# A change to a kernel

A Trainium2 kernel in raw Bass. Each change is traced through the code before it is run; then its result is given, and at the end why.

## The inputs

From the reference program:

~~~python
kernel_name = 'mk_rec_standalone_d1_rec_r8_4e0ca1'
~~~

The reference program's inputs, by name, type and shape:

~~~text
r_x: int32 [32, 2048]
L0_rec_emb_v: float32 [12500, 64]
L0_rec_at_w: float32 [64, 64]
L0_rec_at_b: float32 [64]
L0_rec_at_h: float32 [64, 1]
L0_rec_p: float32 [64, 1]
L0_rec_w0: float32 []
L0_rec_w1: float32 [12500, 1]
~~~

## The kernel

This version passes the check below.

~~~python
import itertools
from contextlib import ExitStack
import concourse.bass as bass
from concourse import mybir
FIELDS, BATCH, EMB, HID, VOCAB = 32, 2048, 64, 64, 12500
QUARTERS = 4
NB = BATCH // QUARTERS
NM = NB // QUARTERS
FILL_M = 4
FILLS = NM // FILL_M
GROUP = FILL_M * QUARTERS
TILES = 2 * FILL_M
GATHERS = 2 * TILES
STEPS = FIELDS // 4
ROUNDS = 2 * STEPS
COLS = GROUP * FIELDS
ORDER = [(s, g) for s in range(STEPS) for g in range(2)]
FIRST_ORDER = [(s, g) for g in range(2) for s in range(STEPS // 2)] + ORDER[ROUNDS // 2:]
TURN_BEFORE, LATE_TURN = 6, 12
LATE_FILLS = (1, 2)
LOOP_BEFORE = 2
SCORED_AFTER = {5: (-1, (6, 7)), 11: (0, (0, 1, 2)), 15: (0, (3, 4, 5))}
LAST_STEPS = (6, 7)
X_SLOTS, H_SLOTS, Z_SLOTS = 4, 8, 3
RAW_SLOT = 5
HALF_FIELDS = FIELDS // 2
ROW = EMB + 1
EMB_AT, W1_AT = (1, 0), (0, EMB)
JOINT = EMB + 2
RUN = VOCAB // 128 // 4 * 4
PIECES = 4
PIECE = RUN // PIECES
MAIN = 128 * RUN
TAIL_RUN = 4
PLAIN_FILLS = 1
TAIL = (VOCAB - MAIN) // TAIL_RUN
GROUP_AFTER = (0, 3, 7, 10)
LANES, IN_FLIGHT, HELD_FILLS = 4, 3, 4
def segments(s):
    low = 2 * s + 1
    return [(2 * s, low, FIELDS, 0), (HALF_FIELDS + 2 * s, 0, low, HALF_FIELDS)]
def turn_before(t):
    return LATE_TURN if isinstance(t, int) and t in LATE_FILLS else TURN_BEFORE
def z_slot(t, r):
    return (r if r < turn_before(t) else r + 1) % Z_SLOTS
TURN_SLOT = TURN_BEFORE % Z_SLOTS
def z_before(t, r):
    if r == 2:
        return -3
    if r < 2:
        return r - 2
    return r - 2 if turn_before(t) <= r < turn_before(t) + 2 else r - 3
def afm_kernel(nc, r_x, emb_v, at_w, at_b, at_h, p, w0, w1, out):
    fp32, bf16 = mybir.dt.float32, mybir.dt.bfloat16
    int32, uint32 = mybir.dt.int32, mybir.dt.uint32
    ALU = mybir.AluOpType
    ACT = mybir.ActivationFunctionType
    AX = mybir.AxisListType
    table = nc.dram_tensor("table", (VOCAB, JOINT), fp32, kind="Internal").ap()
    ctx = ExitStack()
    with ctx:
        def sb(name, shape, dt=fp32):
            return ctx.enter_context(nc.sbuf_tensor(name, shape, dt))
        def ps(name, shape):
            return ctx.enter_context(nc.psum_tensor(name, shape, fp32))
        def sem(name):
            return ctx.enter_context(nc.semaphore(name))
        w_sb = sb("w_sb", [128, HID])
        bias = sb("bias", [128, 1])
        hcol = sb("hcol", [128, 1])
        pcol = sb("pcol", [128, 1])
        pmask = sb("pmask", [128, 2])
        w0_sb = sb("w0_sb", [QUARTERS, 1])
        ident = sb("ident", [128, 128])
        score_w = sb("score_w", [128, STEPS, FIELDS])
        zeros = sb("zeros", [128, COLS], bf16)
        upper = sb("upper", [128, FIELDS])
        jrow_i = sb("jrow_i", [128, FIELDS], int32)
        prow_i = sb("prow_i", [128, 1], int32)
        step_i = sb("step_i", [128, STEPS, FIELDS // STEPS, STEPS], int32)
        own_step = sb("own_step", [128, STEPS, FIELDS])
        bits_i = sb("bits_i", [128, 4], int32)
        row_i = sb("row_i", [128, 1])
        row_q = sb("row_q", [128, 1])
        first_half = sb("first_half", [128, 1])
        upper_first = sb("upper_first", [128, FIELDS])
        lower_last = sb("lower_last", [128, HALF_FIELDS])
        pick_Q = sb("pick_Q", [128, QUARTERS])
        pick = sb("pick", [128, 2 * QUARTERS - 1])
        idx_raw = sb("idx_raw", [128, NB], int32)
        idx = sb("idx", [128, NB], uint32)
        joint_idx = sb("joint_idx", [128, NB], uint32)
        raw_w1 = sb("raw_w1", [128, RUN])
        joined = sb("joined", [128, RUN, JOINT])
        tail = sb("tail", [TAIL, TAIL_RUN, JOINT])
        tail_w1 = sb("tail_w1", [TAIL, TAIL_RUN])
        rows = [sb(f"rows{i}", [128, TILES, 2, ROW]) for i in range(2)]
        V = [sb(f"V{i}", [128, 2 * GROUP, FIELDS]) for i in range(2)]
        pV = sb("pV", [128, 2 * GROUP, 2, 2, FIELDS // 2])
        X = sb("X", [128, X_SLOTS, 2, 2 * COLS])
        H = sb("H", [128, H_SLOTS, 2, 2 * COLS])
        raw = H[:, RAW_SLOT:H_SLOTS, :, :].rearrange("p s h c -> p (s h c)").rearrange("p (r e) -> p r e", e=EMB)
        gram = [sb(f"gram{i}", [128, GROUP, FIELDS]) for i in range(2)]
        gram_last = sb("gram_last", [128, GROUP, HALF_FIELDS])
        prod = sb("prod", [128, GROUP, FIELDS])
        idx_wrap, idx_sum = [z[:, :, :].rearrange("p b j -> p (b j)") for z in (gram[0], prod)]
        part = sb("part", [128, FILLS * GROUP])
        w1_all = sb("w1_all", [128, QUARTERS, NM])
        y_sb = sb("y_sb", [QUARTERS, QUARTERS, NM])
        warm = sb("warm", [QUARTERS, 1])
        Z = ps("Z", [128, Z_SLOTS, 2, COLS])
        SG = [ps(f"SG{i}", [128, GROUP, FIELDS]) for i in range(2)]
        logit = Z[0:QUARTERS, 0:2, :, 0:NM].rearrange("a s h m -> a (s h) m")
        idx_loaded = sem("idx_loaded")
        idx_chain = sem("idx_chain")
        idx_ready = sem("idx_ready")
        w1_loaded = sem("w1_loaded")
        raw_loaded = [sem(f"raw_loaded{k}") for k in range(PIECES)]
        rows_joined = [sem(f"rows_joined{k}") for k in range(PIECES)]
        tail_loaded = sem("tail_loaded")
        w1_joined = sem("w1_joined")
        table_stored = sem("table_stored")
        w_loaded = sem("w_loaded")
        h_loaded = sem("h_loaded")
        p_loaded = sem("p_loaded")
        bias_loaded = sem("bias_loaded")
        w0_loaded = sem("w0_loaded")
        zeros_ready = sem("zeros_ready")
        iotas_ready = sem("iotas_ready")
        mask_chain = sem("mask_chain")
        consts_ready = sem("consts_ready")
        pmask_ready = sem("pmask_ready")
        score_w_cleared = sem("score_w_cleared")
        ident_cleared = sem("ident_cleared")
        ident_ready = sem("ident_ready")
        w1_first = sem("w1_first")
        rows_landed = [sem(f"rows_landed{lane}") for lane in range(LANES)]
        first_turned = sem("first_turned")
        first_v = sem("first_v")
        rows_gathered = [sem(f"rows_gathered{i}") for i in range(2)]
        rows_turned = sem("rows_turned")
        w1_kept = sem("w1_kept")
        v_ready = sem("v_ready")
        pv_ready = sem("pv_ready")
        x_ready = sem("x_ready")
        z_ready = sem("z_ready")
        hid_ready = sem("hid_ready")
        scored = sem("scored")
        gram_ready = sem("gram_ready")
        gram_halves = sem("gram_halves")
        gram_masked = sem("gram_masked")
        prod_ready = sem("prod_ready")
        part_ready = sem("part_ready")
        sigmoid_loaded = sem("sigmoid_loaded")
        logit_ready = sem("logit_ready")
        y_ready = sem("y_ready")
        y_stored = sem("y_stored")
        block = ctx.enter_context(nc.Block())
        def over_fills(eng, fill):
            fill(0, 0, True, False)
            fill(1, 1, False, False)
            fill(2, 0, False, False)
            with eng.Fori(3, FILLS - 2, 2) as t:
                fill(t, 1, False, False)
                fill(t + 1, 0, False, False)
            fill(FILLS - 1, (FILLS - 1) % 2, False, True)
        def gathered(t, parity):
            return 16 * GATHERS // 2 * (t - parity - HELD_FILLS + 2)
        def landed(gathers):
            return 16 * gathers // LANES
        def piece(dram, k):
            return dram[0:MAIN, :].rearrange("(p r) k -> p r k", p=128)[:, k * PIECE:(k + 1) * PIECE, :]
        def last_rows(dram):
            return dram[MAIN:VOCAB, :].rearrange("(p r) k -> p r k", r=TAIL_RUN)
        def load_idx(eng, q):
            eng.dma_start(idx_raw[q * FIELDS:(q + 1) * FIELDS, :], r_x[:, q * NB:(q + 1) * NB]).then_inc(idx_loaded, 16)
        def load_piece(eng, k):
            eng.dma_start(raw[:, k * PIECE:(k + 1) * PIECE, :], piece(emb_v, k)).then_inc(raw_loaded[k], 16)
        def store_piece(eng, k):
            eng.dma_start(piece(table, k), joined[:, k * PIECE:(k + 1) * PIECE, :]).then_inc(table_stored, 16)
        @block.sync
        def _(sp):
            for q in range(QUARTERS // 2):
                load_idx(sp, q)
            for k in range(PIECES):
                load_piece(sp, k)
            sp.dma_start(tail[:, :, 1:1 + EMB], last_rows(emb_v)).then_inc(tail_loaded, 16)
            sp.wait_ge(w1_joined, 4)
            for k in range(PIECES):
                sp.wait_ge(rows_joined[k], 1)
                store_piece(sp, k)
            sp.wait_ge(tail_loaded, 16)
            sp.dma_start(last_rows(table), tail[:, :, :]).then_inc(table_stored, 16)
            sp.wait_ge(y_ready, 1)
            sp.dma_start(out.rearrange("(q a m) o -> a q (m o)", q=QUARTERS, a=QUARTERS), y_sb[:, :, :]).then_inc(y_stored, 16)
            sp.wait_ge(y_stored, 16)
        @block.gpsimd
        def _(pool):
            nc.gpsimd.iota(prow_i[:, :], pattern=[[0, 1]], base=0, channel_multiplier=1)
            nc.gpsimd.iota(step_i[:, :, :, :], pattern=[[1, STEPS], [0, FIELDS // STEPS], [-1, STEPS]], base=0,
                           channel_multiplier=0)
            nc.gpsimd.iota(jrow_i[:, :], pattern=[[1, FIELDS]], base=0, channel_multiplier=0).then_inc(iotas_ready, 1)
            nc.gpsimd.memset(ident[:, :], 0.0).then_inc(ident_cleared, 1)
            pool.wait_ge(ident_cleared, 1)
            nc.gpsimd.affine_select(out=ident[:, :], in_=ident[:, :], compare_op=ALU.not_equal, fill=1.0, base=0,
                                    pattern=[[-1, 128]], channel_multiplier=1).then_inc(ident_ready, 1)
            flat = table.rearrange("v (k o) -> (v k) o", o=1)
            def gather(t, paced=False):
                joint, held = t >= PLAIN_FILLS, t < HELD_FILLS
                source, at_rows = (flat, joint_idx) if joint else (emb_v, idx)
                for g in range(2):
                    for m in range(FILL_M):
                        if paced and g == 0 and m == 0:
                            pool.wait_ge(gram_ready, t - 1)
                        elif paced and m % 2 == 0:
                            pool.wait_ge(z_ready, ROUNDS * (t - 2) + GROUP_AFTER[2 * g + m // 2])
                        for half in range(2):
                            n = GATHERS * t + 2 * (FILL_M * g + m) + half
                            if held and n >= IN_FLIGHT:
                                pool.wait_ge(rows_landed[(n - IN_FLIGHT) % LANES], 16 * ((n - IN_FLIGHT) // LANES + 1))
                            col = (2 * half + g) * NM + t * FILL_M + m
                            c0, c1 = (0, ROW) if joint else (EMB_AT[half], EMB_AT[half] + EMB)
                            arrived = rows_landed[n % LANES] if held else rows_gathered[t % 2]
                            pool.indirect_dma_start(out=rows[t % 2][:, g * FILL_M + m, half, c0:c1], out_offset=None,
                                                    in_=source,
                                                    in_offset=bass.IndirectOffsetOnAxis(ap=at_rows[:, col:col + 1], axis=0)
                                                    ).then_inc(arrived, 16)
            plain_w1 = [(Q, n) for n in range(PLAIN_FILLS * FILL_M) for Q in range(QUARTERS)]
            def gather_w1(Q, n):
                at = bass.IndirectOffsetOnAxis(ap=idx[:, Q * NM + n:Q * NM + n + 1], axis=0)
                pool.indirect_dma_start(out=w1_all[:, Q, n:n + 1], out_offset=None, in_=w1, in_offset=at
                                        ).then_inc(w1_first, 16)
            pool.wait_ge(idx_ready, 1)
            gather(0)
            pool.wait_ge(idx_ready, 4)
            pool.wait_ge(table_stored, 16 * (PIECES + 1))
            gather(1)
            pool.wait_ge(first_turned, 2)
            gather(2)
            for t in range(3, FILLS):
                pool.wait_ge(rows_turned, t - 2)
                pool.wait_ge(w1_kept, 2 * (t - 1 - PLAIN_FILLS))
                gather(t, paced=True)
            for Q, n in plain_w1:
                gather_w1(Q, n)
        @block.vector
        def _(dve):
            nc.vector.memset(zeros[:, :], 0.0).then_inc(zeros_ready, 1)
            dve.wait_ge(idx_loaded, 16 * QUARTERS)
            for k, (m0, m1) in enumerate(((0, FILL_M), (FILL_M, NM))):
                raws, wrap, total, ok = [z[:, :].rearrange("p (a m) -> p a m", a=QUARTERS)[:, :, m0:m1]
                                         for z in (idx_raw, idx_wrap, idx_sum, idx)]
                nc.vector.tensor_scalar(wrap, raws, 0.0, float(VOCAB), ALU.is_lt, ALU.mult).then_inc(idx_chain, 1)
                dve.wait_ge(idx_chain, 2 * k + 1)
                nc.vector.tensor_tensor(total, raws, wrap, ALU.add).then_inc(idx_chain, 1)
                dve.wait_ge(idx_chain, 2 * k + 2)
                nc.vector.tensor_scalar(ok, total, 0.0, float(VOCAB - 1), ALU.max, ALU.min).then_inc(idx_ready, 1)
            dve.wait_ge(idx_ready, 2)
            for half in range(2):
                cols = slice(half * 2 * NM, (half + 1) * 2 * NM)
                nc.vector.tensor_scalar(joint_idx[:, cols], idx[:, cols], float(JOINT), float(half), ALU.mult, ALU.add
                                        ).then_inc(idx_ready, 1)
            dve.wait_ge(w1_loaded, 32)
            for c in (0, 1 + EMB):
                nc.vector.tensor_copy(joined[:, :, c], raw_w1[:, :]).then_inc(w1_joined, 1)
                nc.vector.tensor_copy(tail[:, :, c], tail_w1[:, :]).then_inc(w1_joined, 1)
            for k in range(PIECES):
                dve.wait_ge(raw_loaded[k], 16)
                r0, r1 = k * PIECE, (k + 1) * PIECE
                nc.vector.tensor_copy(joined[:, r0:r1, 1:1 + EMB], raw[:, r0:r1, :]).then_inc(rows_joined[k], 1)
            nc.vector.memset(score_w[:, :, :], 0.0).then_inc(score_w_cleared, 1)
            nc.vector.memset(pick[:, :], 0.0).then_inc(mask_chain, 1)
            dve.wait_ge(iotas_ready, 1)
            dve.wait_ge(mask_chain, 1)
            nc.vector.memset(pick[:, QUARTERS - 1:QUARTERS], 1.0)
            nc.vector.tensor_scalar(bits_i[:, 0:1], prow_i[:, :], 15, 1, ALU.bitwise_and, ALU.logical_shift_left)
            nc.vector.tensor_scalar(bits_i[:, 1:2], prow_i[:, :], 4, 1, ALU.logical_shift_right, ALU.bitwise_and)
            nc.vector.tensor_scalar(bits_i[:, 2:3], prow_i[:, :], 4, 2, ALU.logical_shift_right, ALU.bitwise_and)
            nc.vector.tensor_scalar(bits_i[:, 3:4], prow_i[:, :], 6, None, ALU.logical_shift_right).then_inc(mask_chain, 1)
            dve.wait_ge(mask_chain, 2)
            nc.vector.tensor_tensor(row_i[:, :], bits_i[:, 0:1], bits_i[:, 1:2], ALU.add)
            nc.vector.tensor_tensor(row_q[:, :], bits_i[:, 2:3], bits_i[:, 3:4], ALU.add).then_inc(mask_chain, 1)
            dve.wait_ge(mask_chain, 3)
            nc.vector.tensor_scalar(upper[:, :], jrow_i[:, :], row_i[:, :], None, ALU.is_gt)
            nc.vector.tensor_scalar(first_half[:, :], row_i[:, :], float(HALF_FIELDS), None, ALU.is_lt)
            nc.vector.tensor_scalar(lower_last[:, :], jrow_i[:, HALF_FIELDS:FIELDS], row_i[:, :], None, ALU.is_lt)
            nc.vector.tensor_scalar(own_step[:, :, :], step_i[:, :, :, :].rearrange("p s a e -> p s (a e)"), 0.0, None,
                                    ALU.is_equal)
            nc.vector.tensor_scalar(pick_Q[:, :], jrow_i[:, 0:QUARTERS], row_q[:, :], None, ALU.is_equal).then_inc(mask_chain, 1)
            nc.vector.memset(pmask[:, :], 0.0).then_inc(mask_chain, 1)
            dve.wait_ge(mask_chain, 4)
            nc.vector.tensor_scalar(upper_first[:, :], upper[:, :], first_half[:, :], None, ALU.mult).then_inc(mask_chain, 1)
            dve.wait_ge(mask_chain, 6)
            dve.wait_ge(p_loaded, 32)
            for half in range(2):
                rng = slice(64 * half, 64 * half + 64)
                last = nc.vector.tensor_copy(pmask[rng, half:half + 1], pcol[rng, :])
            last.then_inc(pmask_ready, 1)
            dve.wait_ge(score_w_cleared, 1)
            dve.wait_ge(h_loaded, 32)
            for half in range(2):
                rng = slice(64 * half, 64 * half + 64)
                own = slice(HALF_FIELDS * half, HALF_FIELDS * half + HALF_FIELDS)
                last = nc.vector.tensor_scalar(score_w[rng, :, own], own_step[rng, :, own], hcol[rng, 0:1], None, ALU.mult)
            last.then_inc(consts_ready, 1)
            def mask_gram(t, parity):
                dve.wait_ge(gram_ready, t + 1)
                nc.vector.tensor_tensor(gram_last[:, :, :], SG[parity][:, :, HALF_FIELDS:FIELDS],
                                        lower_last[:, :].unsqueeze(1).to_broadcast([128, GROUP, HALF_FIELDS]), ALU.mult)
                nc.vector.tensor_tensor(gram[parity][:, :, :], SG[parity][:, :, :],
                                        upper_first[:, :].unsqueeze(1).to_broadcast([128, GROUP, FIELDS]), ALU.mult
                                        ).then_inc(gram_halves, 1)
                dve.wait_ge(gram_halves, t + 1)
                nc.vector.tensor_tensor(gram[parity][:, :, 0:HALF_FIELDS], gram[parity][:, :, 0:HALF_FIELDS],
                                        gram_last[:, :, :], ALU.add).then_inc(gram_masked, 1)
            def weigh(t, parity):
                dve.wait_ge(gram_masked, t + 1)
                dve.wait_ge(scored, STEPS * (t + 1))
                nc.vector.tensor_tensor(prod[:, :, :], SG[parity][:, :, :], gram[parity][:, :, :],
                                        ALU.mult).then_inc(prod_ready, 1)
            def sum_pairs(t):
                dve.wait_ge(prod_ready, t + 1)
                nc.vector.tensor_reduce(part[:, bass.ds(t * GROUP, GROUP)], prod[:, :, :], AX.X, ALU.add
                                        ).then_inc(part_ready, 1)
            def products(t, parity, first, last):
                if not first:
                    dve.wait_ge(v_ready, t)
                for r, (s, g) in enumerate(FIRST_ORDER if first else ORDER):
                    if first and r in (0, STEPS // 2):
                        dve.wait_ge(first_v, g + 1)
                    if r == 8:
                        mask_gram(t, parity)
                    if r == 10 and not first:
                        weigh(t - 1, 1 - parity)
                    if r == 12 and not first:
                        sum_pairs(t - 1)
                    if not first:
                        dve.wait_ge(z_ready, ROUNDS * t + r - 2 * X_SLOTS + 1)
                    elif s >= X_SLOTS:
                        dve.wait_ge(z_ready, FIRST_ORDER.index((s - X_SLOTS, g)) + 1)
                    xs = X[:, s % X_SLOTS, :, g * COLS:(g + 1) * COLS].rearrange("p c (b j) -> p c b j", j=FIELDS)
                    for i, p0, p1, shift in segments(s):
                        shape = [128, 2, GROUP, p1 - p0]
                        b0 = g * GROUP
                        vj = V[parity][:, b0:b0 + GROUP, shift + p0:shift + p1].unsqueeze(1).to_broadcast(shape)
                        vi = V[parity][:, b0:b0 + GROUP, i:i + 2].rearrange("p b c -> p c b")
                        xo = xs[:, :, :, p0:p1]
                        last_one = nc.vector.tensor_tensor(xo, vj, vi.unsqueeze(3).to_broadcast(shape), ALU.mult)
                    last_one.then_inc(x_ready, 1)
            over_fills(dve, products)
            weigh(FILLS - 1, (FILLS - 1) % 2)
            sum_pairs(FILLS - 1)
        @block.scalar
        def _(act):
            def keep_v(t, parity):
                act.wait_ge(rows_turned, t)
                if not (isinstance(t, int) and t == 1):
                    act.wait_ge(x_ready, ROUNDS * (t - 1))
                    act.wait_ge(gram_ready, t - 1)
                nc.scalar.copy(V[parity][:, :, :], Z[:, TURN_SLOT, :, :].rearrange("p g (b f) -> p (g b) f", f=FIELDS)
                               ).then_inc(v_ready, 1)
            def keep_pv(t, parity, half):
                if isinstance(t, int) and t == 0:
                    act.wait_ge(first_v, 2)
                    act.wait_ge(pmask_ready, 1)
                else:
                    act.wait_ge(v_ready, t)
                    act.wait_ge(gram_ready, t)
                nc.scalar.activation(pV[:, :, half, :, :], V[parity][:, :, :].rearrange("p b (i c) -> p b c i", c=2),
                                     ACT.Copy, scale=pmask[:, half:half + 1]).then_inc(pv_ready, 1)
            def keep_w1(t, parity):
                for half in range(2):
                    src = rows[parity][:, :, half, W1_AT[half]].rearrange("p (g m) -> p g m", g=2)
                    nc.scalar.copy(w1_all[:, 2 * half:2 * half + 2, bass.ds(t * FILL_M, FILL_M)], src
                                   ).then_inc(w1_kept, 1)
            for q in range(QUARTERS // 2, QUARTERS):
                load_idx(nc.scalar, q)
            nc.scalar.dma_start(raw_w1[:, :], w1[0:MAIN, :].rearrange("(p r) o -> p (r o)", p=128)).then_inc(w1_loaded, 16)
            for half in range(2):
                lo, hi = half * 64, half * 64 + 64
                nc.scalar.dma_start(w_sb[lo:hi, :], at_w).then_inc(w_loaded, 16)
            for half in range(2):
                lo, hi = half * 64, half * 64 + 64
                nc.scalar.dma_start(bias[lo:hi, :], at_b.rearrange("(h o) -> h o", o=1)).then_inc(bias_loaded, 16)
                nc.scalar.dma_start(pcol[lo:hi, :], p).then_inc(p_loaded, 16)
                nc.scalar.dma_start(hcol[lo:hi, :], at_h).then_inc(h_loaded, 16)
            nc.scalar.dma_start(tail_w1[:, :], w1[MAIN:VOCAB, :].rearrange("(p r) o -> p (r o)", r=TAIL_RUN)).then_inc(w1_loaded, 16)
            nc.scalar.dma_start(w0_sb[:, :], w0.to_broadcast([QUARTERS, 1])).then_inc(w0_loaded, 16)
            act.wait_ge(ident_ready, 1)
            nc.scalar.activation(warm[:, :], ident[0:QUARTERS, 0:1], ACT.Sigmoid).then_inc(sigmoid_loaded, 1)
            def first_keep_v(g):
                act.wait_ge(first_turned, g + 1)
                nc.scalar.copy(V[0][:, g * GROUP:(g + 1) * GROUP, :], SG[1][:, :, :]).then_inc(first_v, 1)
            first_keep_v(0)
            act.wait_ge(bias_loaded, 32)
            def relus(t, parity, first, last):
                for r in range(ROUNDS):
                    if not last and not first:
                        late = turn_before(t) == LATE_TURN
                        if r == turn_before(t):
                            keep_v(t + 1, 1 - parity)
                        if r == (14 if late else 12):
                            keep_pv(t + 1, 1 - parity, 0)
                            keep_w1(t + 1, 1 - parity)
                        if r == (15 if late else 14):
                            keep_pv(t + 1, 1 - parity, 1)
                    if first and r == STEPS // 2:
                        first_keep_v(1)
                        for half in range(2):
                            keep_pv(0, 0, half)
                    act.wait_ge(z_ready, ROUNDS * t + r + 1)
                    s, g = (FIRST_ORDER if first else ORDER)[r]
                    if g == 0 and (not first or s >= H_SLOTS):
                        act.wait_ge(scored, STEPS * t + s - H_SLOTS + 1)
                    nc.scalar.activation(H[:, s % H_SLOTS, :, COLS * g:COLS * g + COLS], Z[:, z_slot(t, r), :, :], ACT.Relu,
                                         bias=bias[:, 0:1]).then_inc(hid_ready, 1)
                if first:
                    keep_v(1, 1)
                    for half in range(2):
                        keep_pv(1, 1, half)
                    keep_w1(1, 1)
            over_fills(act, relus)
            act.wait_ge(w0_loaded, 16)
            act.wait_ge(logit_ready, 1)
            nc.scalar.activation(y_sb[:, :, :], logit,
                                 ACT.Sigmoid, bias=w0_sb[:, 0:1]).then_inc(y_ready, 1)
        @block.tensor
        def _(pe):
            def turn(t, parity):
                if isinstance(t, int) and t < HELD_FILLS:
                    for lane in range(LANES):
                        pe.wait_ge(rows_landed[lane], landed(GATHERS * (t + 1)))
                    pe.nop(nofuse=True)
                else:
                    pe.wait_ge(rows_gathered[parity], gathered(t, parity))
                embs = rows[parity][:, :, :, :].rearrange("p t h k -> p t (h k)")
                for g in range(2):
                    for m in range(FILL_M):
                        last = nc.tensor.transpose(Z[:, TURN_SLOT, g, 128 * m:128 * m + 128],
                                                   embs[:, g * FILL_M + m, 1:1 + 2 * EMB], ident[:, :])
                last.then_inc(rows_turned, 1)
            def first_turn(g):
                for lane in range(LANES):
                    pe.wait_ge(rows_landed[lane], landed(GATHERS // 2 * (g + 1)))
                pe.nop(nofuse=True)
                if g == 1:
                    pe.wait_ge(first_v, 1)
                embs = rows[0][:, :, :, :].rearrange("p t h k -> p t (h k)")
                banked = SG[1][:, :, :].rearrange("p b f -> p (b f)")
                for m in range(FILL_M):
                    last = nc.tensor.transpose(banked[:, 128 * m:128 * m + 128],
                                               embs[:, g * FILL_M + m, 1:1 + 2 * EMB], ident[:, :])
                last.then_inc(first_turned, 1)
            def keep_busy(n):
                for _ in range(n):
                    nc.tensor.matmul(SG[0][0:32, :, :], zeros[:, 0:32], zeros[:, :].rearrange("p (b j) -> p b j", j=FIELDS),
                                     start=True, stop=True)
            def hidden(t, r, first, last):
                pe.wait_ge(x_ready, ROUNDS * t + r + 1)
                if r == turn_before(t) + 2 and not first and not last:
                    pe.wait_ge(v_ready, t + 1)
                elif not first or r >= Z_SLOTS:
                    pe.wait_ge(hid_ready, ROUNDS * t + z_before(t, r) + 1)
                pe.nop(nofuse=True)
                s, g = (FIRST_ORDER if first else ORDER)[r]
                for half in range(2):
                    k = slice(64 * half, 64 * half + 64)
                    for par in range(2):
                        done = nc.tensor.matmul(Z[64 * par:64 * par + 64, z_slot(t, r), half, :], w_sb[k, :],
                                                X[k, s % X_SLOTS, par, COLS * g:COLS * g + COLS], start=True, stop=True)
                done.then_inc(z_ready, 1)
            def scores(t, parity, s):
                order = FIRST_ORDER if isinstance(t, int) and t == 0 else ORDER
                pe.wait_ge(hid_ready, ROUNDS * t + order.index((s, 1)) + 1)
                if s == 0:
                    if isinstance(t, int) and t == 0:
                        pe.wait_ge(consts_ready, 1)
                    pe.wait_ge(gram_masked, t + 1)
                for g in range(2):
                    for half in range(2):
                        at = 32 * (2 * g + half)
                        hid = H[:, s % H_SLOTS, half, g * COLS:(g + 1) * COLS]
                        last = nc.tensor.matmul(SG[parity][at:at + 32, :, :], score_w[:, s, :],
                                                hid.rearrange("p (b j) -> p b j", j=FIELDS),
                                                start=(s == 0), stop=(s == STEPS - 1), skip_group_check=True)
                last.then_inc(scored, 1)
            def grams(t, parity):
                pe.wait_ge(pv_ready, 2 * t + 2)
                if not (isinstance(t, int) and t <= 1):
                    pe.wait_ge(prod_ready, t - 1)
                for b in range(GROUP):
                    for g in range(2):
                        for half in range(2):
                            at = 32 * (2 * g + half)
                            last = nc.tensor.matmul(SG[parity][at:at + 32, b, :],
                                                    pV[:, g * GROUP + b, half, :, :].rearrange("p c i -> p (c i)"),
                                                    V[parity][:, g * GROUP + b, :], start=(b == 0), stop=(b == GROUP - 1),
                                                    skip_group_check=True)
                last.then_inc(gram_ready, 1)
            pe.wait_ge(ident_ready, 1)
            first_turn(0)
            pe.wait_ge(zeros_ready, 1)
            keep_busy(6)
            pe.wait_ge(w_loaded, 32)
            def products(t, parity, first, last, rounds=range(ROUNDS)):
                for r in rounds:
                    if r == turn_before(t) and not first and not last:
                        pe.wait_ge(hid_ready, ROUNDS * t + turn_before(t) - Z_SLOTS + 1)
                        turn(t + 1, 1 - parity)
                    hidden(t, r, first, last)
                    if first and r == 3:
                        first_turn(1)
                    if first and r == 5:
                        grams(0, 0)
                    if first and r == ROUNDS - 1:
                        pe.wait_ge(hid_ready, ROUNDS - 1)
                        turn(1, 1)
                    if r in SCORED_AFTER:
                        back, steps = SCORED_AFTER[r]
                        for s in steps:
                            if back == 0:
                                scores(t, parity, s)
                            elif not first:
                                scores(t - 1, 1 - parity, s)
                    if r == ROUNDS - 1 and not last:
                        grams(t + 1, 1 - parity)
            def linear_term():
                pe.wait_ge(w1_first, 16 * QUARTERS * PLAIN_FILLS * FILL_M)
                pe.wait_ge(w1_kept, 2 * (FILLS - PLAIN_FILLS))
                pe.wait_ge(hid_ready, ROUNDS * FILLS)
                for Q in range(QUARTERS):
                    for q in range(QUARTERS):
                        rng = slice(32 * q, 32 * q + 32)
                        nc.tensor.matmul(logit[:, q, :], pick[rng, QUARTERS - 1 - Q:2 * QUARTERS - 1 - Q],
                                         w1_all[rng, Q, :], start=(Q == 0), stop=False,
                                         tile_position=(32 * q, 0), skip_group_check=True)
            head, rest = range(LOOP_BEFORE), range(LOOP_BEFORE, ROUNDS)
            products(0, 0, True, False)
            products(1, 1, False, False)
            products(2, 0, False, False)
            products(3, 1, False, False, head)
            with pe.Fori(3, FILLS - 2, 2) as t:
                products(t, 1, False, False, rest)
                products(t + 1, 0, False, False)
                products(t + 2, 1, False, False, head)
            products(FILLS - 1, (FILLS - 1) % 2, False, True, rest)
            for s in LAST_STEPS:
                scores(FILLS - 1, (FILLS - 1) % 2, s)
            linear_term()
            by_q = part[:, :].rearrange("p (m q) -> p q m", q=QUARTERS)
            for done, m0, m1 in ((FILLS - 1, 0, NM - FILL_M), (FILLS, NM - FILL_M, NM)):
                pe.wait_ge(part_ready, done)
                for q in range(QUARTERS):
                    last = nc.tensor.matmul(logit[:, q, m0:m1], pick_Q[:, :], by_q[:, q, m0:m1],
                                            start=False, stop=True, skip_group_check=True)
            last.then_inc(logit_ready, 1)
_INS = ["r_x", "L0_rec_emb_v", "L0_rec_at_w", "L0_rec_at_b", "L0_rec_at_h", "L0_rec_p", "L0_rec_w0", "L0_rec_w1"]
def kernel(**inputs):
    import numpy as _np
    import concourse.bacc as _bacc
    from concourse import mybir as _mybir
    from concourse.bass_utils import run_bass_kernel_spmd as _run
    nc = _bacc.Bacc("TRN2", target_bir_lowering=False, num_devices=1)
    arrays, args = {}, []
    for name in _INS:
        a = _np.ascontiguousarray(inputs[name])
        if a.ndim == 0:
            a = a.reshape(1, 1)
        arrays[f"in_{name}_dram"] = a
        args.append(nc.dram_tensor(f"in_{name}_dram", a.shape, _mybir.dt.from_np(a.dtype), kind="ExternalInput").ap())
    out = nc.dram_tensor("out_dram", (BATCH, 1), _mybir.dt.float32, kind="ExternalOutput").ap()
    afm_kernel(nc, *args, out)
    r = _run(nc, [arrays], core_ids=[0])
    return r.results[0]["out_dram"]
~~~

## The check

Each version is built for the chip and then run in the instruction-level simulator with its race detector on. The run must end, and the outputs must be finite and agree with the reference within bounds. A version can fail by a data race, a semaphore race, a deadlock, NaN or inf, wrong values, a read of memory that it has not written, or a refusal by the build. The simulator fills memory that was never written with NaN and refuses most reads of bytes that still belong to an earlier tile.

## Change 1, to the kernel above

~~~diff
--- before.py
+++ after.py
@@ -16,11 +16,11 @@
 COLS = GROUP * FIELDS
 ORDER = [(s, g) for s in range(STEPS) for g in range(2)]
 FIRST_ORDER = [(s, g) for g in range(2) for s in range(STEPS // 2)] + ORDER[ROUNDS // 2:]
-TURN_BEFORE, LATE_TURN = 6, 12
+TURN_BEFORE, LATE_TURN = 8, 11
 LATE_FILLS = (1, 2)
 LOOP_BEFORE = 2
-SCORED_AFTER = {5: (-1, (6, 7)), 11: (0, (0, 1, 2)), 15: (0, (3, 4, 5))}
-LAST_STEPS = (6, 7)
+SCORED_AFTER = {7: (-1, (4, 5, 6, 7)), 15: (0, (0, 1, 2, 3))}
+LAST_STEPS = (4, 5, 6, 7)
 X_SLOTS, H_SLOTS, Z_SLOTS = 4, 8, 3
 RAW_SLOT = 5
 HALF_FIELDS = FIELDS // 2
~~~

### Trace

1. The hunk alters four constants.
 - `TURN_BEFORE, LATE_TURN` 6, 12 -> 8, 11. This moves `TURN_SLOT`, `z_slot`, `z_before`, the PE `turn`, and the round of `keep_v`; it touches `Z`, `hid_ready`, `rows_turned` and `v_ready`.
 - `SCORED_AFTER` becomes {7: previous fill's 4-7, 15: own 0-3}, touching `SG`, `H` and `scored`.
 - `LAST_STEPS` becomes 4-7.

2. Does one `TURN_SLOT` suit both turn rounds? 8 % 3 = 2 and 11 % 3 = 2. The turn takes the place of one round in the rotation in both cases. `Z[:, 2, ...]` is in bounds.

3. Ordinary fill, turn at 8. Slots for r=0..7 are 0,1,2,0,1,2,0,1. The turn takes 2, and r=8..15 take 0,1,2,0,1,2,0,1.
 - The turn overwrites r=5's slot. Its wait is 16t + 8 - 3 + 1 = 16t+6, so relu 5 is done.
 - r=8 follows r=6 and r=9 follows r=7; `z_before` gives r-2 for both.
 - r=10 reuses slot 2 and waits `v_ready, t + 1`, which is `keep_v`'s completion.
 - r=11 follows r=8, giving r-3. Closed.

4. Late fills 1 and 2, turn at 11. r=8 has slot 2, and the turn's wait is 16t+9, so relu 8 is done. r=11 takes slot 0 (after r=9) and r=12 takes slot 1 (after r=10), both r-2. r=13 takes slot 2 and waits for `v_ready`. r=14 and 15 take 0 and 1, after 11 and 12.

5. Fill boundary. Every fill ends with r=13,14,15 in 2,0,1. The next r=0,1,2 want 14, 15, 13 of the old fill; `z_before` returns -2, -1, -3. All match.

6. First fill: `z_slot(0, r)` also shifts at 8, and no turn happens there. r=10 takes slot 2, last used by r=5, and waits for relu 7, which is later than needed. The turn after r=15 overwrites r=13's slot and waits `hid_ready, ROUNDS - 1` = 15, covering r=14 too.
 Can hidden(1,2), whose `hid_ready` wait is only 14, overwrite slot 2 before `keep_v(1,1)` reads it? PE passes grams(1,1) first, which waits `pv_ready` 4. Those increments come after ACT's `wait_ge(v_ready, 1)`. The read is finished, so this closes.

7. Last fill, t=31: `rest` covers r=2..15 with no turn. r=10 falls to the `elif` and waits for relu 7; slot 2's old user is r=5. The logit overlay on slots 0 and 1 waits `hid_ready, ROUNDS * FILLS`.

8. ACT side. In an ordinary fill `keep_v` sits before relu 8, then pV at 12 and 14. Late: `keep_v` before 11, pV at 14 and 15. Each pV wait on `v_ready, t` names an increment already issued above it. V's old readers are covered by `x_ready, 16t` and `gram_ready, t`. Does PE reach its turn? It needs only relu 5 (or 8), which precedes `keep_v` on ACT. No cycle.

9. Scoring and H reuse. `scored` counts 8t+4 after r=15 of fill t and 8t+8 after r=7 of fill t+1. Relu(t,s=4,g=0) is r=8 and waits 8(t-1)+5. PE issues scores(t-1,4) after hidden r=7, before hidden r=8, and it waits `hid_ready` 16(t-1)+10, from the old fill. Step 7 needs 16t, also the old fill. Relu(t,3) at r=6 waits 8(t-1)+4, met at the old r=15. Does PE need relu 8 before r=7's scores? Hidden r=7 needs relu 4 only. No deadlock.

10. Vector: `weigh(t-1)` at r=10 waits `scored` 8t. PE needs only `x_ready` 16t+8 to get there, and rounds up to 9 are already issued. The grams at r=15 wait `prod_ready` t, from this weigh. `mask_gram` at r=8 precedes scores(t,0) at r=15 through `gram_masked, t + 1`. In fill 0, grams(0,0) runs at r=5, so that wait can be met.

11. Accumulation: steps 0-3 begin with `start=(s == 0)` in SG[parity]; grams(t+1) then writes the other bank; steps 4-7 add without start. The Trainium skill's PSUM page says a `first_mm` clears only its own bank's bits, and SG[0] and SG[1] are each 16*32*4 = 2048 bytes, one bank. Sums survive. All eight steps occur once for every fill, 31 included through `LAST_STEPS`.

12. Fori: `head` holds r=0,1 with no scoring. Inside the loop r=7 scores t-1; the first trip, t=3, scores fill 2, and the last, t=29, ends with the head of 31. Turn(31) falls in fill 30 at r=8.

13. Gathers: gather(3) needs `rows_turned` 1, `w1_kept` 2 and `z_ready` up to 26, while turn(3) is in fill 2 at r=11. gather(4) needs `w1_kept` 4, from fill 1's r=14, and turn(4) is in fill 3. For general t, `z_ready` 16(t-2)+10 precedes turn(t) by most of a fill. Reuse of `rows` still follows turn and `keep_w1`.

14. Nothing fails. The riskiest access is hidden r=10 rewriting slot 2 after the moved turn, closed by `pe.wait_ge(v_ready, t + 1)`; next is relu r=8 against the delayed scores, closed by the `scored` wait. A pass is forecast.

Verdict before the run: it passes the check (chance of passing: 95 in 100).

### Result

The version passed the check. It also gave the right result on a Trainium2 chip.

## Why change 1 passed

A near version failed with a data race:

~~~text
PsumBankConflict: PSUM bank conflict (core 0): Activation READ(Z) and the earlier PE WRITE(Z) both use PSUM bank 4, partitions 0-31, and nothing orders them: the earlier instruction is PE instruction #298 and engine Activation is only synchronized with PE instructions through #294.
Prior Instruction I-3277 :  PE Matmult out=[dt.float32@Z_set+2432:[[3072, 128], [1, 128]]] in=[dt.float32@ident_set:[[128, 128], [1, 128]], dt.float32@rows0_set+391:[[1040, 128], [1, 128]]] start_tensor_calc=True stop_tensor_calc=True is_transpose=True tile_size=(128, 128) tile_position=(0, 0) 
[cut]
~~~

From that version to this one:

~~~diff
--- before.py
+++ after.py
@@ -17,5 +17,5 @@
 ORDER = [(s, g) for s in range(STEPS) for g in range(2)]
 FIRST_ORDER = [(s, g) for g in range(2) for s in range(STEPS // 2)] + ORDER[ROUNDS // 2:]
-TURN_BEFORE, LATE_TURN = 8, 12
+TURN_BEFORE, LATE_TURN = 8, 11
 LATE_FILLS = (1, 2)
 LOOP_BEFORE = 2
~~~

The easiest place to break is the slot that the turn overwrites. `TURN_SLOT = TURN_BEFORE % Z_SLOTS` serves every fill, but fills 1 and 2 turn at `LATE_TURN`. The code therefore needs both turn rounds to be equal modulo 3. Here 8 % 3 = 11 % 3 = 2.

In a late fill, slot 2 was last written by round 8. The wait `ROUNDS * t + turn_before(t) - Z_SLOTS + 1` is then 16t+9, so relu 8 has finished reading. Round 13 rewrites the slot after `v_ready, t + 1`.

The near version had 8 and 12. `TURN_SLOT` stayed 2, while 12 % 3 = 0. Rounds 9, 10 and 11 used slots 0, 1 and 2, and the turn's wait of 16t+10 covered relu 9 only. The transposes could overwrite slot 2 while relu 11 still had to read it.

The message fits this. `Z_set+2432` is 2048 + 384, which is slot 2, g = 0, m = 3. `rows0_set+391` is tile 3 of `rows[0]`, likely the turn of fill 2 made in fill 1. Activation knew PE only through #294, and the fourth transpose is #298. The original 6 and 12 were both 0 modulo 3, which protected the same lines. The congruence comes from the code, and the message shows the conflict.

The trace in hindsight. The deciding steps are 2 and 4: both turn rounds give slot 2, and the late wait of 16t+9 covers relu 8. Recounted and holding: the first fill's waits in step 6, the `scored` thresholds in step 9, the 2048-byte `SG` bank in step 11, and the gather counts 26, 2 and 4 in step 13. The run settles, for the simulator, the order of relu and turn on `Z` and the delayed scoring. The chip run also gave the right result. No step rested on a left-out line.

To carry over. When the round of an out-of-rotation write into a slot ring is moved and one slot constant serves several such rounds, check that all of them are equal modulo the number of slots. Then check that the wait before the write covers the last reader of that very slot.
